# A change to a kernel

A Trainium2 kernel in raw Bass. Each change is traced through the code before it is run; then its result is given, and at the end why.

## The inputs

From the reference program:

~~~python
kernel_name = 'mk_adj_ffn_d1_adj_r2_6eced2'
~~~

The reference program's inputs, by name, type and shape:

~~~text
x: float32 [2048, 512]
adj: float32 [2048, 2048]
L0_ffn_shared_w1: float32 [1024, 512]
L0_ffn_shared_w2: float32 [512, 1024]
L0_ffn_expert_w1: float32 [8, 1024, 512]
L0_ffn_expert_w2: float32 [8, 512, 1024]
L0_ffn_router_w: float32 [8, 512]
L0_ffn_ln_gamma: float32 [512]
L0_ffn_ln_beta: float32 [512]
~~~

## The kernel

This version passes the check below. Parts that the changes do not touch are left out, as marked.

~~~python
from contextlib import ExitStack
import concourse.bass as bass
from concourse import mybir
ALU = mybir.AluOpType
ACT = mybir.ActivationFunctionType
F32 = mybir.dt.float32
F16 = mybir.dt.float16
BF16 = mybir.dt.bfloat16
I32 = mybir.dt.int32
I16 = mybir.dt.int16
AX_X = mybir.AxisListType.X
ds = bass.ds
P = 128
N = 2048
D = 512
F = 1024
E = 8
UNITS = E + 1
NT = N // P
DB = D // P
# ... lines 21 to 24 left out
Y_GROUPS = [(0, 6), (6, 6), (12, 4)]
# ... lines 26 to 30 left out
CHUNK = 1024
CHUNKS = UNITS * F * D // (P * CHUNK)
ROUNDS = 4
ROUND_STEPS = 2 * NT // ROUNDS
EARLY = 6
EARLY_W1 = 2
EARLY0 = CHUNKS - ROUNDS * EARLY
MACROS = 12
STEPS = len(Y_GROUPS) * NT // MACROS
IDLE = 8
# ... lines 41 to 44 left out
RING = 6
AHEAD = RING - 1
PAD = N
ROUTE_TILE = 12
def build(nc, x, adj, adj_t, w1, w2, router_t, gamma, beta, out):
    with ExitStack() as ctx:
        def sb(name, shape, dt):
            return ctx.enter_context(nc.sbuf_tensor(name, shape, dt))
        def sem(name):
            return ctx.enter_context(nc.semaphore(name))
        x1_dram = nc.dram_tensor("x1_scratch", [N, D], F32, kind="Internal").ap()
        h_dram = nc.dram_tensor("h_scratch", [N + P, 2 * D], F16, kind="Internal").ap()
        base_dram = nc.dram_tensor("base_scratch", [N + P, BASE_W], F32, kind="Internal").ap()
        s2_dram = nc.dram_tensor("s2_scratch", [UNITS, D], F32, kind="Internal").ap()
        region = sb("region", [P, 2 * CHUNKS * CHUNK], F16)
        w1t = region[:, 0:CHUNKS * CHUNK]
        w2t = region[:, CHUNKS * CHUNK:2 * CHUNKS * CHUNK]
# ... lines 62 to 68 left out
        late1 = 24 * CHUNK
        xg_r = w1t[:, late1:late1 + 12 * CHUNK].bitcast(F32).rearrange("p (t d) -> p t d", d=D)
# ... lines 71 to 74 left out
        zf = zreg[:, :].bitcast(F32)
        s2bc = zf[:, 7 * D:9 * D].rearrange("p (b d) -> p b d", b=2)
        o_t = zf[:, 9 * D:11 * D].rearrange("p (b d) -> p b d", b=2)
        base_t = zf[:, 11 * D:11 * D + 2 * BASE_W].rearrange("p (b d) -> p b d", b=2)
# ... lines 79 to 84 left out
        hl_end = work[:, 0:4 * HL].rearrange("p (b h n) -> p b h n", b=3, h=2)
        raw = work[:, 6144:6144 + 4096].bitcast(F32).rearrange("p (b n) -> p b n", b=2)
        tern = work[:, 10240:12288].rearrange("p (b n) -> p b n", b=2)
# ... lines 88 to 98 stand in the diff
        part = [work[:, 0:2 * HALF], work[:, 2 * HALF:4 * HALF], hb[:, 0, :], hb[:, 1, :]]
        part = [v.rearrange("p (h n) -> p h n", h=2) for v in part]
        hslot = [hb[:, 0, :], hb[:, 1, :], work[:, 8192:9216], work[:, 9216:10240]]
# ... lines 102 to 121 left out
        s1 = sb("s1", [P, 2 * CHUNKS], F32)
        s2 = sb("s2", [P, CHUNKS], F32)
        rt = sb("rt", [P, DB, E], F32)
        r3 = sb("r3", [P, DB, 3, E], BF16)
        taken = [11 * D + 2 * BASE_W]
        def late(shape, dt=F32):
            n = 1
            for v in shape:
                n *= v
            words = n if dt != F16 else n // 2
            v = zf[:, taken[0]:taken[0] + words]
            taken[0] += words
            v = v.bitcast(dt) if dt != F32 else v
            return v.rearrange("p (a b) -> p a b", a=shape[0]) if len(shape) == 2 else v
        lg = late([NT, E])
        mx = late([NT])
        ex = late([NT, E])
        se = late([NT])
        gate = late([NT])
        key = late([NT, E])
        top = late([NT])
        hot16 = late([NT + 1, E], F16)
        ahead_of = late([E, E])
        til = late([3, E])
        tili = late([2, E], I32)
        sel = late([NT, E])
        rr = late([2, NT], F16)
        ri = late([3, NT], I32)
        past = late([ROUTED_TILES, E])[0:1, :, :]
        lst = late([ROUTED_TILES], I32)
        tacc = late([ROUTED_TILES])[0:1, :]
# ... lines 153 to 156 left out
        lane_hot = zf[:, 4 * D:6 * D].bitcast(F16).rearrange("p (l t) -> p l t", t=NT)
        taken[0] = 6 * D
        tile_tok = late([NT, ROUTED_TILES], F16)
        tile_no = late([ROUTED_TILES])
        tok_pad = late([NT])
        assert taken[0] <= 7 * D
        first_of = sb("first_of", [P, E], F32)
        before = sb("before", [P, E, E], F32)
# ... lines 165 to 168 left out
        pst16 = [bank[6][:, :].bitcast(I16), bank[7][:, :].bitcast(I16)]
# ... lines 170 to 212 left out
        p2_step = sem("p2_step")
        raw_loaded = [sem("raw_loaded0"), sem("raw_loaded1")]
        early_loaded = [sem(f"early_loaded{i}") for i in range(3)]
        abs_ok = sem("abs_ok")
        w_seq = sem("w_seq")
        tern_ok = sem("tern_ok")
        tr_ok = sem("tr_ok")
        turned = sem("turned")
        wt_ok = sem("wt_ok")
# ... lines 222 to 228 left out
        ln_normed = sem("ln_normed")
# ... lines 230 to 236 left out
        ht_in = [sem(f"ht_in{i}") for i in range(RING)]
# ... lines 238 to 258 left out
        cnt_ok = sem("cnt_ok")
        rt_seq = sem("rt_seq")
        slots_ok = sem("slots_ok")
# ... lines 262 to 267 stand in the diff
        gate_stored = sem("gate_stored")
        route_consts = sem("route_consts")
        list_ok = sem("list_ok")
# ... lines 271 to 275 left out
        w1_c = w1.rearrange("u (c b p) d -> (u c) p b d", b=2, p=P)
        w2_c = w2.rearrange("u (c p) f -> (u c) p f", p=P)
        XOPS = 2 * UNROLL
        LN_OPS = 3
# ... lines 280 to 285 stand in the diff
        def early_count(rnd):
            return EARLY if rnd < 2 else EARLY + EARLY_W1
        def early(rnd, s):
            if isinstance(rnd, int) and rnd < 2:
                return EARLY * rnd + s, 2, EARLY0 + EARLY * rnd + s
            q = 2 * EARLY + (EARLY + EARLY_W1) * (rnd - 2) + s
            return (q, 1, EARLY_W1 * (rnd - 2) + s) if s < EARLY_W1 else (q, 2, EARLY0 + EARLY * rnd + s - EARLY_W1)
        def early_at(q):
            rnd = 0
            while q >= early_count(rnd):
                q -= early_count(rnd)
# ... lines 297 to 303 stand in the diff
            return q // 2 % 2 if isinstance(q, int) and q < EARLY_CHUNKS else b
        def later(g, m, s):
            q = EARLY_CHUNKS + STEPS * m + s
            if s == STEPS - 1:
                return q, 2, m
            if isinstance(m, int) and m == MIXED and s == STEPS - 2:
                return q, 2, EARLY0 - 1
            before = m <= MIXED if isinstance(m, int) else g == 0
            return q, 1, (2 * EARLY_W1 if before else 2 * EARLY_W1 - 1) + (STEPS - 1) * m + s
        block = ctx.enter_context(nc.Block())
        @block.sync
        def _(sp):
            def load_a(j, s, first):
                if not first:
                    sp.wait_ge(slo_ok, j - 3)
                sp.dma_start(a_in[:, s, :], adj_j[ds(j, 1), :, :].rearrange("a p n -> (a p) n")).then_inc(a_loaded[s], 16)
                if not (first and s < 2):
                    sp.wait_ge(rest_ok, j - 1)
                sp.dma_start(t_in[:, s % 2, :], adjt_j[ds(j, 1), :, :].rearrange("a p n -> (a p) n")
# ... lines 323 to 325 left out
            def load_x(batch):
                sp.dma_start(xhat[:, ds(UNROLL * batch, UNROLL), :], x_t[:, ds(UNROLL * batch, UNROLL), :]
# ... lines 328 to 332 left out
            with sp.Fori(1, NT // UNROLL - 1) as i:
# ... lines 334 to 339 left out
            sp.dma_start(gb[:, 0, :], gamma.rearrange("(a d) -> a d", a=1).to_broadcast([P, D])).then_inc(small_in, 16)
            sp.dma_start(gb[:, 1, :], beta.rearrange("(a d) -> a d", a=1).to_broadcast([P, D])).then_inc(small_in, 16)
            sp.dma_start(rt[:, :, :], router_t.rearrange("(b p) e -> p b e", p=P)).then_inc(small_in, 16)
            def turn(q):
                q, kind, c = early_at(q)
                dst = (w1t if kind == 1 else w2t)[:, ds(c * CHUNK, CHUNK)]
                sp.wait_ge(tern_ok, q + 1)
                sp.dma_start(dst.bitcast(I16).rearrange("p (k r) -> p k r", r=P), steps16[:, q % 2, :], transpose=True
                             ).then_inc(turned, 16)
            def load_early(rnd, s):
                q, kind, c = early(rnd, s)
                if q >= 3:
                    sp.wait_ge(tern_ok, q - 2)
                    if by_dma(q - 3):
                        turn(q - 3)
                if kind == 1:
                    sp.dma_start(raw_early[q % 3].rearrange("p (a d) -> p a d", a=2),
                                 w1_c[c, :, :, :]).then_inc(early_loaded[q % 3], 16)
                else:
                    sp.dma_start(raw_early[q % 3], w2_c[c, :, :]).then_inc(early_loaded[q % 3], 16)
            def load_w(chunk, b):
                q, kind, c = chunk
                sp.wait_ge(tern_ok, q - 1)
                if kind == 1:
                    sp.dma_start(raw[:, b, :].rearrange("p (a d) -> p a d", a=2),
                                 w1_c[ds(c, 1), :, :, :].rearrange("c p b d -> (c p) b d")).then_inc(raw_loaded[b], 16)
                else:
                    sp.dma_start(raw[:, b, :], w2_c[ds(c, 1), :, :].rearrange("c p f -> (c p) f")
# ... lines 368 to 371 left out
            def macro(g, m, first):
                c0, nc_ = Y_GROUPS[g][0] * P, Y_GROUPS[g][1] * P
                for s in range(STEPS):
                    j = STEPS * (m - g * NT // STEPS) + s
                    if g == 2:
                        sp.wait_ge(atlo_ok, 2 * NT + j - 2 if j >= 3 else 2 * NT - (j == 0))
                    elif not (first and s < 2):
                        sp.wait_ge(atlo_ok, STEPS * m + s - 1)
                    sp.dma_start(at_end[:, j % 3, :] if g == 2 else at[:, s % 2, 0:nc_],
                                 adjt_j[ds(j, 1), :, c0:c0 + nc_].rearrange("a p n -> (a p) n")
# ... lines 382 to 388 stand in the diff
                        sp.wait_ge(z_acc, NT)
                    sp.dma_start(xg_r[:, ds(3 * m, 3), :], x_t[:, ds(3 * m, 3), :]).then_inc(xg_in, 16)
            sp.wait_ge(z_acc, Z_GROUPS[0][1])
            def columns_of(n):
                return ht[n % RING].rearrange("p (k t) -> p k t", t=P)
            def load_shared(n):
                if n >= RING:
# ... lines 396 to 402 stand in the diff
                sp.dma_start(columns_of(n), h_dram[n * P:(n + 1) * P, :], transpose=True).then_inc(ht_in[n % RING], 16)
            def load_routed(n):
                sp.wait_ge(hrow_got[n % SLOTS], 16 * ((n - NT) // SLOTS) + 16)
                sp.wait_ge(m1_ok, n - RING + 1)
                sp.dma_start(columns_of(n), hslot[n % SLOTS], transpose=True).then_inc(ht_in[n % RING], 16)
            for g in range(2):
                m0 = g * NT // STEPS
                macro(g, m0, g == 0)
                with sp.Fori(m0 + 1, m0 + NT // STEPS) as m:
                    macro(g, m, False)
            for m in range(IDLE, MACROS - 1):
                macro(2, m, False)
            for n in range(2):
# ... lines 416 to 422 stand in the diff
                load_shared(n)
            sp.wait_ge(s2_stored[1], 64)
            sp.dma_start(s2bc[:, 1, :], s2_dram[0:1, :].to_broadcast([P, D])).then_inc(s2_in[1], 16)
# ... lines 426 to 433 stand in the diff
            sp.wait_ge(s2_stored[0], 64)
            sp.wait_ge(s2_stored[2], 64)
            def load_scale(n, b):
                u = sp.value_load(unit[0:1, ds(n, 1)], min_val=0, max_val=UNITS - 1)
                sp.wait_ge(y_ok, n - 1)
                sp.dma_start(s2bc[:, b, :], s2_dram[ds(u, 1), :].to_broadcast([P, D])).then_inc(s2_in[b], 16)
# ... lines 440 to 445 left out
            sp.dma_start(s2bc[:, 0, :], s2_dram[ds(u, 1), :].to_broadcast([P, D])).then_inc(s2_in[0], 16)
        @block.gpsimd
        def _(pool):
# ... lines 449 to 497 left out
            def norm_pair(t, alone=False, pair=None):
# ... lines 499 to 509 left out
                for b in range(2):
                    pool_wait(hlo_ok, t + b + 1)
                    pool.dma_start(h_dram[ds((t + b) * P, P), :], hb[:, b, :]).then_inc(h_stored[b], 16)
            pool.wait_ge(small_in, 48)
            with pool.Fori(0, Y_GROUPS[2][0] // 2) as i:
# ... lines 515 to 522 left out
            pool.dma_start(h_dram[N:N + P, :], zero_row[:, 0:D].bitcast(F16)).then_inc(pads_stored, 16)
            pool.dma_start(base_dram[N:N + P, :], zero_row).then_inc(pads_stored, 16)
            nc.gpsimd.iota(tile_no, pattern=[[1, ROUTED_TILES]], base=0, channel_multiplier=0,
# ... lines 526 to 532 stand in the diff
            pool.wait_ge(lst_ok, 1)
            def tokens(n):
                return bass.IndirectOffsetOnAxis(ap=lst[:, n - NT:n - NT + 1], axis=0)
            def gather_h(n):
                if n >= NT + SLOTS:
                    pool_wait(ht_in[(n - SLOTS) % RING], 16 * ((n - SLOTS) // RING) + 16)
# ... lines 539 to 564 left out
        def _(act):
            def high_s(j, b, first):
# ... lines 567 to 569 left out
                if not first:
# ... lines 571 to 573 left out
            def high_u(i, s):
                j = UNROLL * i + s
                xj = xhat[:, ds(j, 1), :].rearrange("p a d -> p (a d)")
# ... lines 577 to 580 left out
                nc.scalar.activation(u_hi[:, ds(j * D, D)], xj, ACT.Copy, scale=dinv[:, ds(j, 1)]).then_inc(uhi_ok, 1)
            def x_moment(batch, k):
# ... lines 583 to 586 left out
                if not (isinstance(batch, int) and batch == 1 and k == 0):
                    act.wait_ge(xab_ok, n)
                xt = xhat[:, ds(UNROLL * batch + s, 1), :].rearrange("p a d -> p (a d)")
# ... lines 590 to 597 left out
            def stream_round(i, last):
                for s in range(UNROLL):
# ... lines 600 to 602 left out
                    high_s(UNROLL * i + s, s, isinstance(i, int) and i == 0 and s < 2)
# ... lines 604 to 609 left out
            def part_high(k):
# ... lines 611 to 614 left out
                elif k >= 4:
# ... lines 616 to 626 left out
            def sums(chunk, b, src, first=False):
                q, kind, c = chunk
                if not first:
                    act.wait_ge(tern_ok, q - 1)
                for a in range(2):
                    if not (isinstance(q, int) and q == 0 and a == 0):
                        act.wait_ge(abs_ok, 2 * q + a)
                    nc.scalar.activation(junk[:, :], src[:, a * D:(a + 1) * D], ACT.Abs,
                                         accum_out=asum[:, b, a:a + 1]).then_inc(abs_ok, 1)
            def store_w(chunk, b):
# ... lines 637 to 643 stand in the diff
                nc.scalar.activation(dst, pst16[turn_bank(q, b)], ACT.Sign).then_inc(wt_ok, 1)
            part_high(0)
            part_high(1)
            act.wait_ge(dinvz_ok, 1)
            z_high(0)
            LAG = 3
            def early_sums(q):
                act.wait_ge(early_loaded[q % 3], 16 * (q // 3) + 16)
                sums(early_at(q), q % 2, raw_early[q % 3], q < 2)
            def early_round(rnd):
                for s in range(ROUND_STEPS):
# ... lines 655 to 660 left out
                    if q >= LAG:
                        store_w(early(rnd, s - LAG) if s >= LAG else early(rnd - 1, s - LAG + early_count(rnd - 1)),
                                (q - LAG) % 2)
                    if q < EARLY_CHUNKS - 1:
# ... lines 665 to 670 left out
            def high(g, J, b, first=False):
                nc_ = Y_GROUPS[g][1] * P
                src, dst = at[:, b, 0:nc_], hl[:, b, 0, 0:nc_]
                if g == 2:
                    k = J - 2 * NT
                    src, dst = at_end[:, k % 3, :], hl_end[:, k % 3, 0, :]
                    act.wait_ge(at_end_loaded[k % 3], 16 * (k // 3) + 16)
                    act.wait_ge(p2_step, J - 2 if k >= 3 else 2 * NT - (k == 0))
                else:
                    act.wait_ge(at_loaded[b], 8 * (J - b) + 16)
                    if not first:
                        act.wait_ge(p2_step, J - 1)
                nc.scalar.activation(dst, src, ACT.Copy, scale=A_SCALE).then_inc(athi_ok, 1)
            def macro(g, m, first, norm_t=None, x1_from=None):
                high_step = 0 if g < 2 or x1_from is not None else 1
                for s in range(STEPS):
                    b = s % 2
                    if not (first and s < 2) and (s != 1 or x1_from is None):
                        high(g, STEPS * m + s, b)
# ... lines 690 to 702 stand in the diff
                        for e in range(2):
                            h_high(norm_t + e, e)
                    if s == 0 and x1_from is not None:
                        high(g, STEPS * m + 1, 1)
                        store_x1(g - 1, x1_from)
            def h_high(t, b):
                act.wait_ge(h_ok, t + 1)
                if not (isinstance(t, int) and t < 2):
# ... lines 711 to 718 left out
            def store_s2(part, c0, c1, base):
                act.wait_ge(s2t_ok, part + 1)
                for k in range(4):
                    act.dma_start(s2_rows[k, c0:c1, :], s2t[32 * k + c0 - base:32 * k + c1 - base, :]
                                  ).then_inc(s2_stored[part], 16)
            store_w(early(ROUNDS - 1, early_count(ROUNDS - 1) - LAG), (EARLY_CHUNKS - LAG) % 2)
# ... lines 725 to 728 left out
            early_sums(EARLY_CHUNKS - 1)
            macro(0, 0, True)
            store_s2(0, EARLY0, CHUNKS, S2_FROM[0])
            with act.Fori(1, 4) as m:
                macro(0, m, False)
            macro(1, 4, False, x1_from=xg_r[:, 0:6, :])
            store_s2(1, 0, 4, S2_FROM[1])
            act.wait_ge(x1_stored, 48)
            macro(1, 5, False)
            with act.Fori(6, 8) as m:
                macro(1, m, False, 2 * m - 12)
            macro(2, 8, False, 4, x1_from=xg_r[:, 6:12, :])
            act.wait_ge(x1_stored, 96)
# ... lines 742 to 750 stand in the diff
                for half in range(2):
                    act.wait_ge(pre_ok, 2 * n + half + 1)
                    if lead >= 1:
                        act.wait_ge(h1lo_ok, 2 * n + half - 1)
                    cols = slice(half * 512, half * 512 + 512)
                    nc.scalar.activation(h1[:, cols], pre[:, cols], ACT.Silu).then_inc(h1_ok, 1)
                    if lead >= 2:
                        act.wait_ge(m2_ok, n - 1)
                    if lead == 1:
                        act.wait_ge(ln_normed, 14)
                        act.wait_ge(x1_stored, 16 * NT // 2)
                    act.wait_ge(h1_ok, 2 * n + half + 1)
                    nc.scalar.activation(h1hl[:, b, 0, cols], h1[:, cols], ACT.Copy, scale=U_SCALE).then_inc(h1hi_ok, 1)
            def shared_store(n, b):
                act.wait_ge(y_ok, n + 1)
                act.dma_start(base_dram[ds(n * P, P), 0:D], base_t[:, b, 0:D]).then_inc(y_stored[b], 16)
# ... lines 767 to 770 left out
            def next_base(n, b):
                act.wait_ge(y_stored[b], 8 * (n - b))
                act.dma_start(base_t[:, b, 0:D], x1_t[:, ds(n, 1), :].rearrange("p a d -> p (a d)")
                              ).then_inc(base_in[b], 16)
            def shared_tile(n, r):
                tile(n, r % 2, min(n, 2) if isinstance(n, int) else 2)
                if not (isinstance(n, int) and n < 2):
                    next_base(n, r % 2)
                if not (isinstance(n, int) and n == 0):
# ... lines 780 to 795 stand in the diff
            with act.Fori(NT // 2 + 1, TILES // 2) as i:
                for b in range(2):
                    tile(2 * i + b, b, 2)
            tile(TILES - 1, 0, 2)
        @block.vector
        def _(dve):
# ... lines 802 to 805 left out
            def x_stats(batch, s):
                t = UNROLL * batch + s
                chained(nc.vector.bn_stats(st4[:, s, :], xhat[:, ds(t, 1), :].rearrange("p a d -> p (a d)")),
# ... lines 809 to 821 left out
            def x_scales(batch, first):
                dve.wait_ge(xr_ok, batch + 1)
                if not first:
# ... lines 825 to 829 left out
            def sums_of(j, s):
# ... lines 831 to 837 left out
                nc.vector.scalar_tensor_tensor(out=kept[:, :, ds(j, 1), :].rearrange("p g j n -> p g (j n)"),
# ... lines 839 to 846 left out
            def dinv_of(j, b):
                deg, root = dv[:, b, 1:2], dv[:, b, 3:4]
                dve.wait_ge(deg_root, j + 1)
                nc.vector.scalar_tensor_tensor(out=dinv[:, ds(j, 1)], in0=deg, scalar=-1.0, in1=root,
                                               op0=ALU.is_gt, op1=ALU.mult).then_inc(dinv_ok, 1)
            def lows(j, s):
# ... lines 853 to 856 left out
                xj = xhat[:, ds(j, 1), :].rearrange("p a d -> p (a d)")
                dve.wait_ge(uhi_ok, j + 1)
                nc.vector.scalar_tensor_tensor(out=u_lo[:, ds(j * D, D)], in0=xj, scalar=dinv[:, ds(j, 1)],
                                               in1=u_hi[:, ds(j * D, D)], op0=ALU.mult,
                                               op1=ALU.subtract).then_inc(ulo_ok, 1)
            def stream_round(i, last):
                for s in range(UNROLL):
                    j = UNROLL * i + s
                    more = s < UNROLL - 1 or not last
                    first = isinstance(i, int) and i == 0 and s == 0
                    if first:
# ... lines 868 to 874 left out
                    if not first:
# ... lines 876 to 888 left out
            with dve.Fori(1, NT // UNROLL - 1) as i:
# ... lines 890 to 905 left out
            def ternary(chunk, b, src, first=False):
                q, kind, c = chunk
                base, n = WOPS * q, 0
                dve.wait_ge(abs_ok, 2 * q + 2)
                if kind == 1:
                    k, width, scale, total = 2, D, s1[:, ds(2 * c, 2)], asum[:, b, 0:2]
                else:
                    k, width, scale, total = 1, F, s2[:, ds(c, 1)], thr[:, b, 1, 1:2]
                    nc.vector.tensor_scalar(total, asum[:, b, 0:1], asum[:, b, 1:2], None, ALU.add).then_inc(w_seq, 1)
                    n += 1
                    dve.wait_ge(w_seq, base + n)
                nc.vector.tensor_scalar(scale, total, 1.0 / width, QMIN, ALU.mult, ALU.max)
                nc.vector.tensor_scalar(thr[:, b, 0, 0:k], total, 1.0 / width, QMIN, ALU.mult, ALU.max).then_inc(w_seq, 1)
                n += 1
                dve.wait_ge(w_seq, base + n)
                nc.vector.reciprocal(thr[:, b, 0, 0:k], thr[:, b, 0, 0:k]).then_inc(w_seq, 1)
                n += 1
# ... lines 923 to 936 stand in the diff
                    dve.sem_inc(w_seq, 1)
                    n += 1
                assert n == WOPS
                ins.then_inc(tern_ok, 1)
            def early_round(rnd):
                for s in range(ROUND_STEPS):
# ... lines 943 to 945 left out
                    if s < early_count(rnd):
                        q = early(rnd, s)[0]
                        if q < EARLY_CHUNKS - 1:
                            ternary(early(rnd, s), q % 2, raw_early[q % 3], q < 2)
# ... lines 950 to 957 left out
            def turn_s2(part, done):
                dve.wait_ge(tern_ok, done)
                if part:
                    dve.wait_ge(s2_stored[part - 1], 64)
                nc.vector.transpose(s2t[:, :], s2[:, S2_FROM[part]:S2_FROM[part] + 32]).then_inc(s2t_ok, 1)
            def norm_parts(part, t, pair=None):
                pair = t // 2 if pair is None else pair
                if isinstance(t, int) and t >= 12:
                    x1 = [xg_z[:, t - 12 + b, :] for b in range(2)]
                else:
                    x1 = [xg_r[:, ds(t + b, 1), :].rearrange("p a d -> p (a d)") for b in range(2)]
# ... lines 969 to 981 left out
                for b in range(2):
                    nc.vector.scalar_tensor_tensor(out=xb[:, b, :], in0=x1[b], scalar=mvb[:, b, 0:1], in1=gb[:, 0, :],
                                                   op0=ALU.subtract, op1=ALU.mult).then_inc(ln_normed, 1)
                for b in range(2):
                    dve.wait_ge(ln_normed, t + b + 1)
                    nc.vector.scalar_tensor_tensor(out=xb[:, b, :], in0=xb[:, b, :], scalar=rb[:, b, 1:2],
                                                   in1=gb[:, 1, :], op0=ALU.mult, op1=ALU.add).then_inc(h_ok, 1)
            def low(g, J, b):
                nc_ = Y_GROUPS[g][1] * P
                src, dst = at[:, b, 0:nc_], hl[:, b, :, 0:nc_]
                if g == 2:
                    src, dst = at_end[:, (J - 2 * NT) % 3, :], hl_end[:, (J - 2 * NT) % 3, :, :]
                dve.wait_ge(athi_ok, J + 1)
                nc.vector.scalar_tensor_tensor(out=dst[:, 1, :], in0=src, scalar=A_SCALE, in1=dst[:, 0, :],
                                               op0=ALU.mult, op1=ALU.subtract).then_inc(atlo_ok, 1)
            NORM_STEPS = {0: (), 1: (0, 2), 2: (0, 2)}
            def macro(g, m, norm_t=None, x1_from=None, norm_pair=None):
                for s in range(STEPS):
                    b = s % 2
                    if not (isinstance(m, int) and m == 0 and s < 2) and (s != 1 or x1_from is None):
                        low(g, STEPS * m + s, b)
# ... lines 1003 to 1009 stand in the diff
            def x1_of_group(g, xg):
                t0, count = Y_GROUPS[g]
                x_rows = xg if g < 2 else raw[:, :, :].rearrange("p b (t d) -> p (b t) d", d=D)
                if g < 2:
                    dve.wait_ge(xg_in, 16 * Y_GROUPS[2][0] // 3)
                dve.wait_ge(p2_step, NT * (g + 1))
# ... lines 1016 to 1027 left out
            last = EARLY_CHUNKS - 1
            ternary(early_at(last), last % 2, raw_early[last % 3])
# ... lines 1030 to 1036 left out
            turn_s2(0, EARLY_CHUNKS)
            with dve.Fori(1, 4) as m:
                macro(0, m)
            turn_s2(1, EARLY_CHUNKS + 4 * STEPS)
            macro(1, 4, x1_from=xg_r[:, 0:6, :])
            with dve.Fori(5, 8) as m:
                macro(1, m, 2 * m - 10, norm_pair=m - 5)
            macro(2, 8, 6, x1_from=xg_r[:, 6:12, :])
            for m in range(9, MACROS - 1):
                macro(2, m, 2 * m - 10)
            macro(2, MACROS - 1)
            x1_of_group(2, xg_z)
            LO = 2
            def tile(n, b, shared, lead, u, between=()):
                for half in range(2):
# ... lines 1052 to 1054 left out
                    nc.vector.tensor_tensor(
                        pre[:, half * 512:(half + 1) * 512].rearrange("p (f t) -> p f t", f=4),
                        ps_h[b][half][:, :].rearrange("p (f t) -> p f t", f=4),
                        s1[:, ds(u * FB + half * 4, 4)].rearrange("p (f a) -> p f a", a=1).to_broadcast([P, 4, P]),
# ... lines 1059 to 1061 left out
                for half in range(2):
                    dve.wait_ge(h1hi_ok, 2 * n + half + 1)
                    cols = slice(half * 512, half * 512 + 512)
                    nc.vector.scalar_tensor_tensor(out=h1hl[:, b, 1, cols], in0=h1[:, cols], scalar=U_SCALE,
                                                   in1=h1hl[:, b, 0, cols], op0=ALU.mult,
                                                   op1=ALU.subtract).then_inc(h1lo_ok, 1)
            def route(n, r=None):
                lgs = ps_lg[(n if r is None else r) % 2]
                row = lambda v: v[:, ds(n, 1), :].rearrange("p a e -> p (a e)")
# ... lines 1071 to 1073 left out
                chained(nc.vector.tensor_reduce(mx[:, ds(n, 1)], row(lg), AX_X, ALU.max), l_seq, LO * n + 2)
                nc.vector.scalar_tensor_tensor(out=row(key), in0=row(lg), scalar=mx[:, ds(n, 1)], in1=first_of[:, :],
# ... lines 1076 to 1095 left out
            def shared_tile(n, r, routes=(), between=()):
                lead = min(n, 2) if isinstance(n, int) else 2
                tile(n, r % 2, True, lead, 0, between)
                if not (isinstance(n, int) and n == 0):
                    output(n - 1, (r + 1) % 2, True, min(n - 1, 2) if isinstance(n, int) else 2)
# ... lines 1101 to 1117 stand in the diff
                chained(ins, rt_seq, q[0])
            column = lambda v, width: v.rearrange("p (t a) -> p t a", a=1).to_broadcast([P, NT, width])
            dve.wait_ge(l_ok, NT)
# ... lines 1121 to 1124 left out
            tile(ROUTE_TILE - 1, 1, True, 2, 0)
            output(ROUTE_TILE - 2, 0, True, 2)
# ... lines 1127 to 1146 left out
            tile(ROUTE_TILE, 0, True, 2, 0, [(mark_lanes,)])
            output(ROUTE_TILE - 1, 1, True, 2)
# ... lines 1149 to 1163 left out
            shared_tile(ROUTE_TILE + 1, 1, [], [(list_of_tokens,)])
            for n in range(ROUTE_TILE + 2, NT):
                shared_tile(n, n % 2)
            dve.wait_ge(unit_ok, 1)
            def load_unit(n):
                return dve.value_load(unit[0:1, ds(n, 1)], min_val=0, max_val=UNITS - 1)
# ... lines 1170 to 1175 left out
            with dve.Fori(NT // 2 + 1, TILES // 2 - 1) as i:
# ... lines 1177 to 1186 left out
        def _(pe):
            def parts(dst, a_hi, a_lo, b_hi, b_lo, start):
                nc.tensor.matmul(dst, a_hi, b_hi, start=start, stop=False, skip_group_check=True)
                nc.tensor.matmul(dst, a_hi, b_lo, start=False, stop=False, skip_group_check=True)
                return nc.tensor.matmul(dst, a_lo, b_hi, start=False, stop=False, skip_group_check=True)
            def block_j(j, s, start, last_one=False):
                pe.wait_ge(ulo_ok, j + 1)
                for k in range(Z_GROUPS[0][1]):
                    c = slice(k * P, (k + 1) * P)
                    last = parts(acc[k], hl_z[:, s % 2, 0, c], hl_z[:, s % 2, 1, c], u_hi[:, ds(j * D, D)],
                                 u_lo[:, ds(j * D, D)], start)
# ... lines 1198 to 1202 left out
            def turn_w(chunk, b, first):
                q, kind, c = chunk
                if by_dma(q):
                    return
                bank_ = turn_bank(q, b)
                pe.wait_ge(tern_ok, q + 1)
                if not isinstance(q, int) or q >= EARLY_CHUNKS:
                    pe.wait_ge(wt_ok, q - 1)
                elif q >= 4:
                    pe.wait_ge(wt_ok, q - 3)
                for k in range(8):
                    dst = (k % 4) * 2 + k // 4 if kind == 1 else k
                    last = nc.tensor.transpose(pst[bank_][:, dst * P:(dst + 1) * P], tern[:, b, k * P:(k + 1) * P], ident[:, :])
                last.then_inc(tr_ok, 1)
# ... lines 1217 to 1220 left out
            def early_round(g, rnd, first):
                t0, count, banks = Z_GROUPS[g]
                opening, closing = rnd == 2 * (g - 1), rnd == 2 * g - 1
                for k8 in range(ROUND_STEPS):
# ... lines 1225 to 1227 left out
                    for k in range(count):
# ... lines 1229 to 1231 left out
                        last = parts(acc[banks[k]], *s_jk, u_hi[:, ds(j * D, D)], u_lo[:, ds(j * D, D)], opens)
# ... lines 1233 to 1236 left out
                    if k8 < (EARLY if g == 1 else EARLY + EARLY_W1) and not (first and k8 == 0):
                        if k8:
                            chunk = early(rnd, k8 - 1)
                        elif g == 1:
# ... lines 1241 to 1243 left out
                        turn_w(chunk, (k8 - 1) % 2, first and k8 <= 2)
# ... lines 1245 to 1249 left out
            def macro(g, m, first):
                t0, count = Y_GROUPS[g]
                for s in range(STEPS):
# ... lines 1253 to 1263 stand in the diff
                    zj_hi = z_hi[:, ds(j, 1), :].rearrange("p a d -> p (a d)")
                    zj_lo = z_lo[:, ds(j, 1), :].rearrange("p a d -> p (a d)")
                    opens = first and s == 0 and g == 0
                    for k in (2, 3, 4, 5, 0, 1) if opens else range(count):
                        if opens:
                            pe.wait_ge(zlo_ok, Z_LAST[k])
                        if first and s == 0 and g:
# ... lines 1271 to 1273 left out
                        last = parts(acc[k], *s_jk, zj_hi, zj_lo, first and s == 0)
                    last.then_inc(p2_step, 1)
                    if late_turn:
                        turn_w(later(g, m, 0), 0, False)
            for g in range(2):
                m0 = g * NT // STEPS
                macro(g, m0, True)
                with pe.Fori(m0 + 1, m0 + NT // STEPS) as m:
# ... lines 1282 to 1288 stand in the diff
                b = n % 2
                columns_in(n)
                if n >= 2:
                    pe.wait_ge(pre_ok, 2 * n - 2)
                for f in range(FB):
                    for d in range(DB):
                        w = w1t[:, ds(u * (4 * CHUNK) + (f // 2) * CHUNK + d * 2 * P + (f % 2) * P, P)]
                        for h in range(2):
                            c = (h * DB + d) * P
                            last = nc.tensor.matmul(ps_h[b][f // 4][:, (f % 4) * P:(f % 4 + 1) * P], w,
                                                    ht[n % RING][:, c:c + P], start=(f % 4 == 0 and d == 0 and h == 0),
                                                    stop=False, skip_group_check=True)
                last.then_inc(m1_ok, 1)
            def logits(n):
# ... lines 1303 to 1306 left out
                for d in range(DB):
                    for h in range(2):
                        c = (h * DB + d) * P
                        last = nc.tensor.matmul(lgs[:, 0:3 * E], ht[n % RING][:, c:c + P],
# ... lines 1311 to 1313 left out
            def second_product(n, u, ahead=None):
# ... lines 1315 to 1318 left out
                for f in range(FB):
                    if f == FB // 4 and ahead is not None:
                        nxt = load_unit(ahead)
                    w = w2t[:, ds(u * (4 * CHUNK), 4 * CHUNK)].rearrange("p (d f c) -> p f d c", d=DB, f=FB)[:, f, :, :]
                    for h in range(2):
                        last = nc.tensor.matmul(ps_y[b][:, :].rearrange("p (d c) -> p d c", d=DB),
# ... lines 1325 to 1329 left out
                return pe.value_load(unit[0:1, n:n + 1], min_val=0, max_val=UNITS - 1)
            pe.wait_ge(x1_ok, Y_GROUPS[2][0])
# ... lines 1332 to 1338 stand in the diff
            logits(1)
            pe.wait_ge(x1_ok, NT)
            second_product(0, 0)
            logits(2)
            for n in range(2, AHEAD + 1):
# ... lines 1344 to 1347 left out
            for n in range(AHEAD + 1, ROUTE_TILE - 1):
                first_product(n, 0)
                second_product(n - 1, 0)
                logits(n + AHEAD)
            first_product(ROUTE_TILE - 1, 0)
            second_product(ROUTE_TILE - 2, 0)
# ... lines 1354 to 1361 left out
            first_product(ROUTE_TILE, 0)
            second_product(ROUTE_TILE - 1, 0)
            first_product(ROUTE_TILE + 1, 0)
# ... lines 1365 to 1368 left out
            last.then_inc(list_ok, 1)
            second_product(ROUTE_TILE, 0)
# ... lines 1371 to 1376 stand in the diff
                first_product(n, u)
                nxt = second_product(n - 1, before_u, n + 1 if n + 1 < TILES else None)
                u, before_u = nxt, u
            second_product(TILES - 1, before_u)
def kernel(x, adj, L0_ffn_shared_w1, L0_ffn_shared_w2, L0_ffn_expert_w1, L0_ffn_expert_w2, L0_ffn_router_w,
# ... lines 1382 to 1396 left out
    args = [nc.dram_tensor(f"in_{k}", v.shape, mybir.dt.from_np(v.dtype), kind="ExternalInput").ap()
            for k, v in arrays.items()]
    out = nc.dram_tensor("out", (N, D), F32, kind="ExternalOutput").ap()
# ... lines 1400 to 1402 left out
~~~

## The check

Each version is built for the chip and then run in the instruction-level simulator with its race detector on. The run must end, and the outputs must be finite and agree with the reference within bounds. A version can fail by a data race, a semaphore race, a deadlock, NaN or inf, wrong values, a read of memory that it has not written, or a refusal by the build. The simulator fills memory that was never written with NaN and refuses most reads of bytes that still belong to an earlier tile. The race detector takes semaphore waits and drains, with what follows from them, as order. Queue order serves between TensorE's matmuls and transposes, except in the row-tile case below; on another engine it does not order a compute instruction's write after an earlier compute instruction's read, whatever the distance. It also counts as data races, when nothing orders them, two engines on one PSUM bank and 32-partition quadrant, reads included; two matmuls from different row tiles of one tiling mode into one bank and quadrant; and two Pool instructions in which different Q7 cores both read or both write the same 16 partitions, the cores being counted from each operand's start partition. A wait on an engine's compute instruction covers its earlier compute instructions. Most reads of SBUF or PSUM bytes last written under another tensor's name are refused, padding included.

## Change 1, to the kernel above

~~~diff
--- before.py
+++ after.py
@@ -88,11 +88,13 @@
         steps16 = work[:, 10240:12288].bitcast(I16).rearrange("p (b n) -> p b n", b=2)
         pre = work[:, 0:2048].bitcast(F32)
         h1 = work[:, 2048:4096].bitcast(F32)
+        late_raw = [zf[:, 4 * D:6 * D], raw[:, 1, :]]
         h1hl = work[:, 4096:8192].rearrange("p (b h n) -> p b h n", b=2, h=2)
         ht = [zf[:, r * D:(r + 1) * D].bitcast(F16) for r in range(4)] + [work[:, 10240:11264], work[:, 11264:12288]]
         xg_z = raw[:, :, :].rearrange("p b (t d) -> p (b t) d", d=D)
         SLOTS = 4
         gb = sb("gb", [P, 2, D], F32)
+        late_words = gb[:, :, :].rearrange("p a d -> p (a d)").bitcast(I16).rearrange("p (b n) -> p b n", b=2)
         xb = sb("xb", [P, 2, D], F32)
         raw_early = [xb[:, :, :].rearrange("p b d -> p (b d)"), raw[:, 0, :], raw[:, 1, :]]
         hb = sb("hb", [P, 2, 2 * D], F16)
@@ -262,6 +264,7 @@
         unit_ok = sem("unit_ok")
         zero_ok = sem("zero_ok")
         s2t_ok = sem("s2t_ok")
+        late_loaded = [sem("late_loaded0"), sem("late_loaded1")]
         pool_waits = sem("pool_waits")
         dve_waits = sem("dve_waits")
         gate_ok = sem("gate_ok")
@@ -280,6 +283,9 @@
         WOPS = 3
         EARLY_CHUNKS = ROUNDS * EARLY + 2 * EARLY_W1
         SHARED_CHUNKS = EARLY_CHUNKS + 4 * STEPS
+        LATE_MACROS = 2
+        LATE_FROM = 2 * CHUNKS - LATE_MACROS * STEPS
+        LATE_TILE = 3
         S2_FROM = (CHUNKS - 32, 0, 0)
         def slot_count(n, b):
             return (n - b) * 8
@@ -297,7 +303,13 @@
                 rnd += 1
             return early(rnd, q)
         def by_dma(q):
-            return isinstance(q, int) and q < EARLY_CHUNKS and q % 2 == 1
+            return isinstance(q, int) and (q >= LATE_FROM or q < EARLY_CHUNKS and q % 2 == 1)
+        def turned_count(q):
+            return 16 * (q // 2 + 1 if q < EARLY_CHUNKS else EARLY_CHUNKS // 2 + q - LATE_FROM + 1)
+        def weight_free(m):
+            return isinstance(m, int) and (m == IDLE or m >= MACROS - LATE_MACROS)
+        def late(i):
+            return later(2, (LATE_FROM - EARLY_CHUNKS + i) // STEPS, i % STEPS)
         def turn_count(q):
             return q // 2 + 1 if isinstance(q, int) and q < EARLY_CHUNKS else q + 1 - EARLY_CHUNKS // 2
         def turn_bank(q, b):
@@ -382,7 +394,7 @@
                                  ).then_inc(at_end_loaded[j % 3] if g == 2 else at_loaded[s % 2], 16)
                     if isinstance(m, int) and m == 0 and s < 2:
                         turn(EARLY_CHUNKS - 3 + 2 * s)
-                    if not (isinstance(m, int) and m == IDLE):
+                    if not weight_free(m):
                         load_w(later(g, m - (g == 2), s), s % 2)
                 if g == 0:
                     if first:
@@ -396,7 +408,7 @@
                     sp.wait_ge(m1_ok, n - RING + 1)
                     sp.wait_ge(r_ok, n - RING + 1)
                 elif n >= 4:
-                    sp.wait_ge(tr_ok, 2 * CHUNKS - EARLY_CHUNKS // 2)
+                    sp.wait_ge(tr_ok, LATE_FROM - EARLY_CHUNKS // 2)
                 else:
                     sp.wait_ge(p2_step, 2 * NT + 2 * n + 2)
                 sp.wait_ge(h_stored[n % 2], 16 * (n // 2) + 16)
@@ -416,7 +428,7 @@
                 load_shared(n)
             macro(2, MACROS - 1, False)
             for b in range(2):
-                sp.wait_ge(tern_ok, 2 * CHUNKS - 1 + b)
+                sp.wait_ge(tern_ok, LATE_FROM - 1 + b)
                 sp.dma_start(raw[:, b, :].rearrange("p (t d) -> p t d", d=D), x_t[:, 12 + 2 * b:14 + 2 * b, :]
                              ).then_inc(xz_in[b], 16)
             for n in range(2, RING):
@@ -426,8 +438,34 @@
             sp.wait_ge(x1_stored, 16 * NT // 2)
             for n in range(2):
                 sp.dma_start(base_t[:, n, 0:D], x1_dram[n * P:(n + 1) * P, :]).then_inc(base_in[n], 16)
+            def load_late(i):
+                q, kind, c = late(i)
+                if i == 0:
+                    sp.wait_ge(p2_step, 3 * NT)
+                elif i == 1:
+                    sp.wait_ge(ln_normed, NT)
+                else:
+                    sp.wait_ge(tern_ok, q - 1)
+                if kind == 1:
+                    sp.dma_start(late_raw[i % 2].rearrange("p (a d) -> p a d", a=2),
+                                 w1_c[c, :, :, :]).then_inc(late_loaded[i % 2], 16)
+                else:
+                    sp.dma_start(late_raw[i % 2], w2_c[c, :, :]).then_inc(late_loaded[i % 2], 16)
+            def turn_late(i):
+                q, kind, c = late(i)
+                dst = (w1t if kind == 1 else w2t)[:, ds(c * CHUNK, CHUNK)]
+                sp.wait_ge(tern_ok, q + 1)
+                sp.dma_start(dst.bitcast(I16).rearrange("p (k r) -> p k r", r=P), late_words[:, i % 2, :], transpose=True
+                             ).then_inc(turned, 16)
+            load_late(0)
             for n in range(RING, NT):
                 load_shared(n)
+                turning = n - RING - LATE_TILE
+                if turning >= 0:
+                    turn_late(turning)
+                if -1 <= turning < LATE_MACROS * STEPS - 2:
+                    load_late(turning + 2)
+            turn_late(7)
             for n in range(NT, NT + 3):
                 load_routed(n)
             sp.wait_ge(unit_ok, 1)
@@ -526,7 +564,7 @@
                            allow_small_or_imprecise_dtypes=True).then_inc(route_consts, 1)
             nc.gpsimd.iota(tok_pad, pattern=[[P, NT]], base=-PAD, channel_multiplier=1,
                            allow_small_or_imprecise_dtypes=True).then_inc(route_consts, 1)
-            pool.wait_ge(tr_ok, 2 * CHUNKS - EARLY_CHUNKS // 2)
+            pool.wait_ge(tern_ok, 2 * CHUNKS)
             nc.gpsimd.iota(lane_no, pattern=[[1, P], [0, NT]], base=0, channel_multiplier=0,
                            allow_small_or_imprecise_dtypes=True).then_inc(route_consts, 1)
             pool.wait_ge(pads_stored, 32)
@@ -637,7 +675,7 @@
                 q, kind, c = chunk
                 dst = (w1t if kind == 1 else w2t)[:, ds(c * CHUNK, CHUNK)]
                 if by_dma(q):
-                    act.wait_ge(turned, 16 * (q // 2) + 16)
+                    act.wait_ge(turned, turned_count(q))
                     nc.scalar.activation(dst, dst.bitcast(I16), ACT.Sign).then_inc(wt_ok, 1)
                     return
                 act.wait_ge(tr_ok, turn_count(q))
@@ -690,13 +728,13 @@
                     past = g == 2 and not (isinstance(m, int) and m == IDLE)
                     mm = m - past
                     if s >= LAG:
-                        if not (isinstance(m, int) and m == IDLE):
+                        if not weight_free(m):
                             store_w(later(g, mm, s - LAG), (s - LAG) % 2)
                     elif first and s:
                         store_w(early(ROUNDS - 1, s - LAG + early_count(ROUNDS - 1)), (s - LAG) % 2)
-                    elif not (first or isinstance(m, int) and m == IDLE + 1):
+                    elif not (first or isinstance(m, int) and weight_free(m - 1)):
                         store_w(later(g, mm - 1, s - LAG + STEPS), (s - LAG) % 2)
-                    if not (isinstance(m, int) and m == IDLE):
+                    if not weight_free(m):
                         act.wait_ge(raw_loaded[b], 32 * mm + 16 * (s // 2) + 16)
                         sums(later(g, mm, s), b, raw[:, b, :])
                     if norm_t is not None and s == high_step:
@@ -742,9 +780,7 @@
             macro(2, 9, False, 6)
             for m in range(10, MACROS):
                 macro(2, m, False, 2 * m - 12)
-            for s in range(STEPS - LAG, STEPS):
-                store_w(later(2, MACROS - 2, s), s % 2)
-            act.wait_ge(abs_ok, 4 * CHUNKS)
+            act.wait_ge(abs_ok, 2 * LATE_FROM)
             nc.scalar.activation(junk[:, 0:1], power[:, 0:1], ACT.Silu)
             store_x1(2, xg_z)
             def tile(n, b, lead):
@@ -780,16 +816,25 @@
                     shared_store(n - 1, (r + 1) % 2)
             for n in range(2):
                 shared_tile(n, n)
-            store_s2(2, 4, EARLY0, S2_FROM[2])
-            with act.Fori(1, ROUTE_TILE // 2) as i:
-                for b in range(2):
-                    shared_tile(2 * i + b, b)
+            def late_weights(n):
+                if 0 <= n - LATE_TILE + 1 < LATE_MACROS * STEPS:
+                    i = n - LATE_TILE + 1
+                    act.wait_ge(late_loaded[i % 2], 16 * (i // 2) + 16)
+                    sums(late(i), i % 2, late_raw[i % 2])
+                if 0 <= n - LATE_TILE - 3 < LATE_MACROS * STEPS:
+                    i = n - LATE_TILE - 3
+                    store_w(late(i), i % 2)
+            for n in range(2, ROUTE_TILE):
+                shared_tile(n, n % 2)
+                late_weights(n)
             act.wait_ge(l_ok, NT + 1)
             nc.scalar.activation(ex[:, :, :], lg[:, :, :], ACT.Exp).then_inc(e_ok, 1)
             for n in range(ROUTE_TILE, NT):
                 shared_tile(n, n % 2)
+                late_weights(n)
                 if n == ROUTE_TILE:
                     store_gate()
+                    store_s2(2, 4, EARLY0, S2_FROM[2])
             tile(NT, 0, 2)
             shared_store(NT - 1, 1)
             tile(NT + 1, 1, 2)
@@ -923,14 +968,15 @@
                 dve.wait_ge(w_seq, base + n)
                 if not first:
                     if by_dma(q - 2):
-                        dve.wait_ge(turned, 16 * ((q - 2) // 2) + 16)
+                        dve.wait_ge(turned, turned_count(q - 2))
                     else:
                         dve.wait_ge(tr_ok, turn_count(q - 2))
                 for a in range(k):
                     cols = slice(a * width, (a + 1) * width)
-                    words, rows = steps16[:, b, cols], src[:, cols]
+                    word_rows = late_words if isinstance(q, int) and q >= LATE_FROM else steps16
+                    words, rows = word_rows[:, b, cols], src[:, cols]
                     if kind == 1 and by_dma(q):
-                        words = steps16[:, b, :].rearrange("p (d a c) -> p a d c", d=DB, a=2)[:, a, :, :]
+                        words = word_rows[:, b, :].rearrange("p (d a c) -> p a d c", d=DB, a=2)[:, a, :, :]
                         rows = rows.rearrange("p (d c) -> p d c", d=DB)
                     ins = nc.vector.tensor_scalar(words, rows, thr[:, b, 0, a:a + 1], None, ALU.mult)
                 if kind == 1:
@@ -1003,7 +1049,7 @@
                     if s == 0 and x1_from is not None:
                         x1_of_group(g - 1, x1_from)
                         low(g, STEPS * m + 1, 1)
-                    if not (isinstance(m, int) and m == IDLE):
+                    if not weight_free(m):
                         ternary(later(g, m - (g == 2), s), b, raw[:, b, :])
                     if norm_t is not None and s in NORM_STEPS[g]:
                         norm_parts(NORM_STEPS[g].index(s), norm_t, norm_pair)
@@ -1101,17 +1147,16 @@
                 for t in routes:
                     route(t, None if isinstance(t, int) else r + AHEAD)
             shared_tile(0, 0, [], [(route, 0), (norm_parts, 0, 12)])
-            turn_s2(2, 2 * CHUNKS)
             norm_parts(1, 12)
             shared_tile(1, 1, [2], [(route, 1), (norm_parts, 0, 14)])
             shared_tile(2, 0, [4], [(route, 3), (norm_parts, 1, 14)])
-            shared_tile(3, 1, [6], [(route, 5)])
-            shared_tile(4, 0, [8], [(route, 7)])
-            shared_tile(5, 1, [10], [(route, 9)])
-            with dve.Fori(3, ROUTE_TILE // 2 - 1) as i:
-                for b in range(2):
-                    shared_tile(2 * i + b, b, [2 * i + b + AHEAD])
-            shared_tile(ROUTE_TILE - 2, 0, [NT - 1])
+            def late_ternary(i):
+                ternary(late(i), i % 2, late_raw[i % 2], i < 2)
+            for n in range(3, AHEAD + 1):
+                shared_tile(n, n % 2, [2 * n], [(route, 2 * n - 1), (late_ternary, n - LATE_TILE)])
+            for n in range(AHEAD + 1, ROUTE_TILE - 1):
+                shared_tile(n, n % 2, [n + AHEAD], [(late_ternary, n - LATE_TILE)])
+            turn_s2(2, 2 * CHUNKS)
             q = [0]
             def rs_(ins):
                 q[0] += 1
@@ -1253,11 +1298,11 @@
                     b = s % 2
                     late_turn = first and g == 1 and s == 1
                     idle = isinstance(m, int) and m == IDLE
-                    if s and not (late_turn or idle):
+                    if s and not (late_turn or weight_free(m)):
                         turn_w(later(g, m - (g == 2), s - 1), (s - 1) % 2, False)
                     elif s == 0 and isinstance(m, int) and m == 0:
                         turn_w(early(ROUNDS - 1, early_count(ROUNDS - 1) - 1), 1, False)
-                    elif s == 0 and not (isinstance(m, int) and m == IDLE + 1):
+                    elif s == 0 and not (isinstance(m, int) and weight_free(m - 1)):
                         turn_w(later(g, m - 1 - (g == 2 and not idle), STEPS - 1), 1, False)
                     pe.wait_ge(atlo_ok, STEPS * m + s + 1)
                     j = STEPS * (m - g * NT // STEPS) + s
@@ -1282,7 +1327,6 @@
                     macro(g, m, False)
             for m in range(IDLE, MACROS):
                 macro(2, m, m == IDLE)
-            turn_w(later(2, MACROS - 2, STEPS - 1), 1, False)
             def columns_in(n):
                 pe.wait_ge(ht_in[n % RING], 16 * (n // RING) + 16)
             def first_product(n, u):
@@ -1332,7 +1376,7 @@
             pe.wait_ge(wt_ok, SHARED_CHUNKS)
             first_product(0, 0)
             pe.wait_ge(r3_ok, 1)
-            pe.wait_ge(wt_ok, 2 * CHUNKS)
+            pe.wait_ge(wt_ok, LATE_FROM)
             logits(0)
             pe.wait_ge(x1_ok, NT - 2)
             first_product(1, 0)
@@ -1371,6 +1415,7 @@
             for n in range(ROUTE_TILE + 2, NT):
                 first_product(n, 0)
                 second_product(n - 1, 0)
+            pe.wait_ge(wt_ok, 2 * CHUNKS)
             pe.wait_ge(unit_ok, 1)
             u, before_u = load_unit(NT), 0
             for n in range(NT, TILES):
~~~

### Trace

1. Hunks in order.
- `late_raw` (zf words 4D..6D and `raw[:, 1, :]`) and `late_words` (`gb` viewed as I16) are new views.
- `late_loaded[0..1]` are new semaphores.
- `LATE_MACROS`, `LATE_FROM` and `LATE_TILE` are new; `by_dma`, `turned_count`, `weight_free` and `late(i)` are new or widened.
- SP: `load_w` is skipped in weight-free macros; the `tr_ok` and `tern_ok` bounds fall to `LATE_FROM`; `load_late` and `turn_late` join the shared loads.
- Pool: the wait before the `lane_no` iota becomes `tern_ok` 2*CHUNKS.
- ACT: `store_w` waits `turned_count`; guards change; `late_weights` is added; the Fori is unrolled; `store_s2(2)` moves.
- DVE: `ternary` picks `late_words`; `late_ternary` goes into tiles 3..10; `turn_s2(2)` moves after them.
- PE: guards change, the last `turn_w` goes, `logits` waits for 64, and a `wt_ok` wait is added before the routed tiles.

2. Numbers. CHUNKS = 9*1024*512/(128*1024) = 36, so 2*CHUNKS = 72. EARLY_CHUNKS = 24 + 4 = 28. STEPS = 4. LATE_FROM = 64. `late(0)` is `later(2, 9, 0)` with q = 64, and `late(7)` has q = 71. `weight_free` holds for m = 8, 10, 11. Group 2 uses mm = m-1, so m = 9 handles q 60..63 and the eight remaining chunks are exactly q 64..71. No chunk is lost or done twice.

3. Do the macro guards leave the last ordinary chunks finished? PE at m = 10, s = 0 sees `weight_free(9)` false and runs `turn_w(later(2, 8, 3))`, q = 63. ACT at m = 10, s = 0..2 stores steps 1..3 of mm 8. PE transposes total 64 - 14 = 50, which equals `LATE_FROM - EARLY_CHUNKS // 2`. The changed `tr_ok` bound is reachable, and `abs_ok` 128 is two per chunk for 64 chunks.

4. Does the second `late` break the allocator of the same name? The printed `late([...])` calls all stand before the new `def late(i)`, and the closures that call `late(i)` run after it. The name is merely rebound. Any later call in left-out lines cannot be judged.

5. Is the target of `turn_late` free? `xg_r` begins at chunk 24 of `w1t`, and each token tile fills 512 fp32 words, one chunk. The late w1 chunks lie near 30..35, over token tiles 6..11. Their norms on DVE end in macro 10 (`2 * m - 10` = 10), and SP waits `x1_stored` 128 before the late loop. `tern_ok` 65 comes from a later DVE instruction. The first eight shared tiles read only unit 0, chunks 0..3. This closes.

6. Is `gb` free when `late_words` is first written? `norm_parts(1, 14)` in shared tile 2 is the last printed reader of `gb`, on DVE. Ternary 0 follows in tile 3, and before its word writes it executes `dve.wait_ge(w_seq, base + n)` on a DVE instruction issued after those reads. A wait on an engine's compute instruction covers its earlier compute instructions. Whether Pool's left-out `norm_pair` body reads `gb` is not shown.

7. Are the late inputs ordered? `load_late(0)` waits p2_step 48, the last group step, for zf 4D..6D. `load_late(1)` waits `ln_normed` 16, so the `xg_z` norms have read `raw[:, 1, :]`. Later loads wait `tern_ok` q-1, the ternary of the same slot two chunks back. `late_loaded[i % 2]` therefore has one DMA in flight per semaphore, and the count 16*(i//2)+16 is exact.

8. Can the SP order deadlock? `turn_late(0)` is issued at n = 9, after `load_shared(9)`, which needs `m1_ok` 4. DVE needs it first at ternary 2 in tile 5, and ACT at `store_w` in tile 6. `turn_late(5)` comes at n = 14 with `m1_ok` 9, before ternary 7 in tile 10. `turn_late(7)` follows `load_shared(15)` with `m1_ok` 10, and ACT needs it after tile 13. No printed cycle appears.

9. Now the shared semaphore `turned`. Previously only odd early chunks used it. Ternary q waited `16 * ((q - 2) // 2) + 16`, and turn q waited `tern_ok` q+1. So turn 27 could issue only after turn 25 had fully landed: one DMA in flight.

In the late phase every chunk turns. `turn_late(i)` waits `tern_ok` 64+i+1. Ternary i+1 waits `turned_count(64 + i - 1)`, the turn of i-1, not of i. Can turns i and i+1 then be in flight together?

10. First trips. Ternaries 0 and 1 have `first` true, so neither waits on `turned`. At n = 9 SP issues turn 0 after `tern_ok` 65. Next comes `load_late(2)`, waiting `tern_ok` 65, then `load_shared(10)`, waiting `m1_ok` 5, `r_ok` 5 and `h_stored`. Then turn 1 waits `tern_ok` 66. None of these needs turn 0 to have landed: ternary 1 runs in DVE tile 4, and the first waiters on turn 0 are ternary 2 in tile 5 and ACT's `store_w(late(0))` after tile 6. So turns 0 and 1 can be open together, both with `.then_inc(turned, 16)`.

11. The wait for turn 0 is `turned_count(64)` = 16*(14 + 0 + 1) = 240. The base is 14*16 = 224. Eight increments from turn 0 and eight from turn 1 reach 240, with neither complete. The Trainium skill's DMA page states exactly this: two DMAs in flight on one semaphore let a wait pass early, and one semaphore is needed per in-flight slot; completion on one issuing queue is not FIFO. Both being SP transposes does not make that count say which one landed.

12. Is a middle trip saved? Ternary 5 in tile 8 waits turn 3 (count 288), while turn 4 needs only ternary 4, which waited for turn 2. Turns 3 and 4 overlap again. At the end, ternary 7 waits turn 5 while turn 6 may be open. The final count for chunk 71, 16*22 = 352, is exact, but the wait for chunk 70 is not.

13. What follows from a wait met early? ACT's Sign could read part of `dst` untransposed. This is a consequence of the same ambiguous count, so the semaphore race is met first.

14. Remaining places. `store_s2(2)` at tile 12 follows DVE's `turn_s2(2, 72)`, and SP waits `s2_stored[2]` only before the routed scales. The PE wait `wt_ok` 72 precedes routed weights. Both close.

15. Forecast: slot reuse, counts and progress hold in the printed lines, but `turned` now carries two unordered transposes at once and is waited on at intermediate counts of 240, 256 and so on. The version should fail with a semaphore race. The remaining doubt is whether the checker treats same-queue DMA completions as ordered.

Verdict before the run: it fails with a semaphore race (chance of passing: 17 in 100).

### Result

The version failed with a semaphore race.

~~~text
SemaphoreRace: Activation (I-2862) waits for semaphore $154 turned >= 336, which can be met by SP (I-592) (incremented it to 336) and also by SP (I-594) (incremented it to 352): on hardware the wait may pass after either.
~~~

## Trying a fix

Steps 9 to 12 found it. The message's 336 is `turned_count(70)`, the ACT wait in `store_w(late(6))`, and 352 belongs to turn 7. Ternary 7 waited only for turn 5, so both can be in flight. A repair must count adjacent late turns on separate semaphores; one per `late_words` slot does so.

~~~diff
--- before.py
+++ after.py
@@ -266,4 +266,5 @@
         s2t_ok = sem("s2t_ok")
         late_loaded = [sem("late_loaded0"), sem("late_loaded1")]
+        late_turned = [sem("late_turned0"), sem("late_turned1")]
         pool_waits = sem("pool_waits")
         dve_waits = sem("dve_waits")
@@ -306,5 +307,7 @@
             return isinstance(q, int) and (q >= LATE_FROM or q < EARLY_CHUNKS and q % 2 == 1)
         def turned_count(q):
-            return 16 * (q // 2 + 1 if q < EARLY_CHUNKS else EARLY_CHUNKS // 2 + q - LATE_FROM + 1)
+            return 16 * ((q if q < EARLY_CHUNKS else q - LATE_FROM) // 2 + 1)
+        def turned_sem(q):
+            return turned if q < EARLY_CHUNKS else late_turned[(q - LATE_FROM) % 2]
         def weight_free(m):
             return isinstance(m, int) and (m == IDLE or m >= MACROS - LATE_MACROS)
@@ -457,5 +460,5 @@
                 sp.wait_ge(tern_ok, q + 1)
                 sp.dma_start(dst.bitcast(I16).rearrange("p (k r) -> p k r", r=P), late_words[:, i % 2, :], transpose=True
-                             ).then_inc(turned, 16)
+                             ).then_inc(late_turned[i % 2], 16)
             load_late(0)
             for n in range(RING, NT):
@@ -676,5 +679,5 @@
                 dst = (w1t if kind == 1 else w2t)[:, ds(c * CHUNK, CHUNK)]
                 if by_dma(q):
-                    act.wait_ge(turned, turned_count(q))
+                    act.wait_ge(turned_sem(q), turned_count(q))
                     nc.scalar.activation(dst, dst.bitcast(I16), ACT.Sign).then_inc(wt_ok, 1)
                     return
@@ -969,5 +972,5 @@
                 if not first:
                     if by_dma(q - 2):
-                        dve.wait_ge(turned, turned_count(q - 2))
+                        dve.wait_ge(turned_sem(q - 2), turned_count(q - 2))
                     else:
                         dve.wait_ge(tr_ok, turn_count(q - 2))
~~~

Turn i+2 follows ternary i+2, which waits for turn i. Each late semaphore therefore has one transpose in flight, and its counts of 16, 32, 48 and 64 are exact. Early chunks keep `turned` and their old counts. No wait is added that turn order does not already supply, so no new cycle appears. The cost is two semaphores; the main risk is a data race on a reused buffer in left-out lines that the first message hid. Chance of passing: 80 in 100.

The patched version passed the check.

The run confirms that the patched version passes the check, data races included; it was not run on a chip. The patch cures the fault: each wait now counts one slot's transposes, and neighbouring turns may still overlap. It gives up nothing of the change and costs two semaphores. Separate semaphores are one repair, not the only one as "must" says: holding turn i+1 back until turn i has landed would also make each count exact on the one semaphore, but it would take away the overlap of neighbouring turns. The data race that the forecast feared in left-out lines did not appear. The printed lines show no other place to mend.

## Why change 1 failed

The deciding rule comes from the message and from the Trainium skill's DMA page: DMAs in flight together must not share one semaphore where a wait for one of them can be met also by another, since an intermediate total does not say which one landed. Before the change, a waited turn had landed before the next could issue. The same page records stale reads on trn2 from such sharing, so on a chip Sign could read an unfinished `dst` (not run).

The trace in hindsight. The forecast was right. Step 9 found the shared semaphore, and step 12 names the wait, ternary 7's on turn 5, that leaves turn 6 open when turn 7 is issued. Recounted, 240, 288 and 352 agree with `turned_count` for chunks 64, 67 and 71.

The message names only the last pair; that turns 0 and 1, or 3 and 4, overlap rests on the printed waits. The doubt in step 15 is settled for turns 6 and 7: their order on the SP queue does not save the wait for 336. Step 6 leaves `norm_pair` open and step 4 leaves left-out `late` calls open; the patched version passes with both as they are. The early read in step 13 is a consequence, which the patched version removes with the same waits.

To carry over. When several DMAs count on one semaphore, check whether DMA i+1 can issue before DMA i has landed and before the wait for DMA i has passed. If it can, and no earlier wait shows the waiter that DMA i has landed, a wait for an intermediate count is ambiguous. Give each slot in flight its own semaphore, issue the next DMA only after the earlier one has landed, or wait for the total of all DMAs in flight.
